# A change to a kernel

A Trainium2 kernel in raw Bass. Each change is traced through the code before it is run; then its result is given, and at the end why.

## The inputs

The reference program's inputs, by name, type and shape:

~~~text
x: float32 [1, 256, 256]
ctx_1024: float32 [1, 4096, 256]
fside_BxSxS2_0: float32 [1, 256, 4096]
mask_BxSxS2_ik1: int32 [1, 256, 4096]
mask_Bx1xS2_bf1: bool [1, 1, 4096]
L0_xattn_wq_k: float32 [256, 256]
L0_xattn_wq_b: float32 [256]
L0_xattn_wk_k: float32 [256, 256]
L0_xattn_wk_b: float32 [256]
L0_xattn_wv_k: float32 [256, 256]
L0_xattn_wv_b: float32 [256]
L0_xattn_wo_k: float32 [256, 256]
L0_xattn_wo_b: float32 [256]
L0_attn_Wq: float32 [256, 256]
L0_attn_Wk: float32 [256, 256]
L0_attn_Wv: float32 [256, 256]
L0_attn_Wo: float32 [256, 256]
L0_ffn_router_w: float32 [256, 8]
L0_ffn_router_b: float32 [8]
L0_ffn_expert_w: float32 [8, 256, 256]
L0_ffn_expert_b: float32 [8, 256]
L1_xattn_wq_kernel: float32 [256, 256]
L1_xattn_wq_bias: float32 [256]
L1_xattn_wk_kernel: float32 [256, 256]
L1_xattn_wk_bias: float32 [256]
L1_xattn_wv_kernel: float32 [256, 256]
L1_xattn_wv_bias: float32 [256]
L1_xattn_wo_kernel: float32 [256, 256]
L1_xattn_wo_bias: float32 [256]
L1_attn_g: float32 [1, 1, 256]
L1_attn_b: float32 [1, 1, 256]
L1_attn_w_qkv: float32 [256, 3072]
L1_attn_w_out: float32 [1024, 256]
L1_attn_b_out: float32 [256]
L1_ffn_Wg: float32 [8, 256]
L1_ffn_W1: float32 [8, 512, 256]
L1_ffn_W2: float32 [8, 256, 512]
L1_ffn_W3: float32 [8, 512, 256]
L2_xattn_Wk: float32 [256, 256]
L2_xattn_bk: float32 [256]
L2_xattn_Wv: float32 [256, 256]
L2_xattn_bv: float32 [256]
L2_xattn_Wq: float32 [256, 256]
L2_xattn_bq: float32 [256]
L2_xattn_Wo: float32 [256, 256]
L2_xattn_bo: float32 [256]
L2_attn_W1: float32 [256, 256]
L2_attn_b1: float32 [256]
L2_attn_W2: float32 [256, 256]
L2_attn_b2: float32 [256]
L2_attn_W3: float32 [256, 256]
L2_attn_b3: float32 [256]
L2_attn_W4: float32 [256, 256]
L2_attn_b4: float32 [256]
L2_ffn_Wg: float32 [8, 256, 256]
L2_ffn_Wu: float32 [8, 256, 256]
L2_ffn_Wd: float32 [8, 256, 256]
L2_ffn_Wr: float32 [256, 8]
L2_ffn_temperature: float32 [1]
L3_xattn_Wq: float32 [256, 256]
L3_xattn_bq: float32 [256]
L3_xattn_Wk: float32 [256, 256]
L3_xattn_bk: float32 [256]
L3_xattn_Wv: float32 [256, 256]
L3_xattn_bv: float32 [256]
L3_xattn_Wo: float32 [256, 256]
L3_xattn_bo: float32 [256]
L3_attn_gamma: float32 [256]
L3_attn_beta: float32 [256]
L3_attn_Wg: float32 [256, 256]
L3_attn_bg: float32 [256]
L3_attn_Wc: float32 [256, 256]
L3_attn_bc: float32 [256]
L3_ffn_w1: float32 [256, 1024]
L3_ffn_b1: float32 [1024]
L3_ffn_w2: float32 [1024, 256]
L3_ffn_b2: float32 [256]
~~~

## The kernel

This version passes the check below. Parts that the changes do not touch are left out, as marked.

~~~python
import math
from contextlib import ExitStack
import concourse.bass as bass
from concourse import mybir
F32 = mybir.dt.float32
BF16 = mybir.dt.bfloat16
I32 = mybir.dt.int32
U32 = mybir.dt.uint32
U8 = mybir.dt.uint8
ALU = mybir.AluOpType
ACT = mybir.ActivationFunctionType
AX = mybir.AxisListType
P = 128
D = 256
NT = 256
QT = NT // P
CT = D // P
KEYS = 4096
KT = KEYS // P
H = 16
HD = D // H
LAYERS = 4
CHUNK = 512
NCHUNK = KEYS // CHUNK
GROUP = 4
NGROUP = KT // GROUP
UNROLL = 4
Q_SCALE = float(HD) ** -0.5
KEYED = 2
SHIELDED = 1
NORM_FILL, FOLD_FILL, TOP_FILL = 16, 6, 28
SOFTMAX_FILL, SCAN_FILL = 12, 12
NEG = -(2.0 ** 100)
E = 8
EPS = 1e-5
PARTS_BESIDE = [3, 2, 2]
PAIRS = [(k, q) for k, n in enumerate(PARTS_BESIDE) for q in range(n)]
R_MAX = 96
R_MASK = R_MAX + 3
ROW_AT = [HD * i for i in range(6)] + [R_MASK + 1]
R_ALL = R_MASK + 1 + HD
K_DONE = 16 * len(PAIRS)
# ... lines 43 to 48 stand in the diff
class Sems:
    def __init__(self, nc, ctx, prefix):
        self.nc, self.prefix, self.made = nc, prefix, {}
        ctx.callback(self.clear)
    def clear(self):
        for sem in self.made.values():
            self.nc.sync.sem_clear(sem)
            self.nc.release_semaphore(sem)
    def __call__(self, name):
        if name not in self.made:
            self.made[name] = self.nc.alloc_semaphore(f"{self.prefix}_{name}")
        return self.made[name]
class Chain:
    def __init__(self, eng, sem):
        self.eng, self.sem, self.n = eng, sem, 0
    def __call__(self, ins):
        self.n += 1
        ins.then_inc(self.sem, 1)
        self.eng.wait_ge(self.sem, self.n)
def wait_apart(eng, sem, value, least):
    value = value if isinstance(value, int) else eng.to_reg(value)
    eng.wait_ge(sem, least)
    eng.wait_ge(sem, value)
class Count:
    def __init__(self):
        self.n = 0
    def next(self):
        self.n += 1
        return self.n - 1
class Core:
    pass
class Stage:
    def __init__(self, S):
        self.S = S
        self.on_sync = self.on_tensor = self.on_scalar = self.on_vector = self.on_gpsimd = lambda eng: None
    def sync(self, f):
        self.on_sync = f
    def tensor(self, f):
        self.on_tensor = f
    def scalar(self, f):
        self.on_scalar = f
    def vector(self, f):
        self.on_vector = f
    def gpsimd(self, f):
        self.on_gpsimd = f
def run_in_turn(nc, first, second, third):
    with nc.Block() as block:
        @block.sync
        def _(sp):
            first.on_sync(sp)
            second.on_sync(sp)
            third.on_sync(sp)
        @block.tensor
        def _(pe):
            first.on_tensor(pe)
            second.on_tensor(pe)
            third.on_tensor(pe)
        @block.scalar
        def _(act):
            first.on_scalar(act)
            second.on_scalar(act)
            third.on_scalar(act)
        @block.vector
        def _(dve):
            first.on_vector(dve)
            second.on_vector(dve)
            third.on_vector(dve)
        @block.gpsimd
        def _(pool):
            first.on_gpsimd(pool)
            second.on_gpsimd(pool)
            third.on_gpsimd(pool)
def norm_dve(c, dve, S, src, dst, n=0):
    for t in range(QT):
        dve.bn_stats(c.stats[:, t, :], src[:, t, :]).then_inc(S("norm_stats"), 1)
    dve.wait_ge(S("norm_stats"), QT * (n + 1))
    for t in range(QT):
        dve.bn_aggr(c.moments[:, t, :], c.stats[:, t, :]).then_inc(S("norm_moments"), 1)
    dve.wait_ge(S("norm_moments"), QT * (n + 1))
    dve.tensor_scalar(c.var[:, :], c.moments[:, :, 1], EPS, None, ALU.add).then_inc(S("norm_var"), 1)
# ... lines 129 to 132 left out
def norm_pool(c, pool, S, n=0):
# ... lines 134 to 136 left out
    for ct in range(CT):
        for t in range(QT):
            ins = pe.transpose(c.ps[:, bank, ct * NT + t * P:ct * NT + (t + 1) * P],
                               src[:, t, ct * P:(ct + 1) * P], c.ident[:, :])
    ins.then_inc(S(name), 1)
def keep_warm(c, pe, n, bank=7):
    for _ in range(n):
        pe.matmul(c.ps[:, bank, :], c.identb[:, :], c.idle[:, :], start=True, stop=True)
def by_tokens_pe(c, pe, out, srcT, w, bias, n_ct=CT):
    for t in range(QT):
        if bias is not None:
            pe.matmul(out[t], c.ones[0:1, 0:P], bias, start=True, stop=False)
        for ct in range(n_ct):
            ins = pe.matmul(out[t], srcT[:, ct, t * P:(t + 1) * P], w[:, ct, :],
                            start=(ct == 0 and bias is None), stop=(ct == n_ct - 1))
    return ins
def add_stream_dve(c, dve, S, bank):
    dve.tensor_tensor(c.x[:, :, :], c.ps[:, bank, :].rearrange("p (t d) -> p t d", t=QT), c.x[:, :, :],
                      ALU.add).then_inc(S("x_added"), 1)
    dve.wait_ge(S("x_added"), 1)
class Operands:
    def __init__(self, c, ctx):
        self.c = c
        self.kop = ctx.enter_context(c.nc.sbuf_tensor("kop", [P, UNROLL, KEYS], BF16))
        self.vraw = ctx.enter_context(c.nc.sbuf_tensor("vraw", [P, UNROLL, KT * HD], F32))
        self.S = Sems(c.nc, ctx, "ops")
    def load_piece(self, eng, l, h, piece):
        u = h % UNROLL
        if piece < len(PAIRS):
            at = ROW_AT[piece]
            eng.dma_start(self.kop[at:at + HD, u, :], self.c.kparts[l, PAIRS[piece][0], HD * h:HD * (h + 1), :])\
               .then_inc(self.S(f"k_loaded{u}"), 16)
        if piece == len(PAIRS):
            eng.dma_start(self.vraw[:, u, :].rearrange("p (n x) -> p n x", n=V_UNITS),
                          self.c.vals[l, :, :].rearrange("p (n h x) -> p n h x", n=V_UNITS, h=H)[:, :, h, :])\
               .then_inc(self.S(f"v_loaded{u}"), 16)
    def load(self, eng, l, h):
        for piece in range(len(PAIRS) + 1):
            self.load_piece(eng, l, h, piece)
    def load_first(self, eng, l):
        for h in range(UNROLL):
            self.load(eng, l, h)
    def load_q(self, eng, sem, heads, pieces):
        for rows, at in pieces:
            eng.dma_start(self.c.qop[at:at + rows.stop - rows.start, heads, :], self.c.qparts[rows, heads, :])\
               .then_inc(sem, 16)
class QueryParts:
    def __init__(self, c, l, rest, qp):
        self.c, self.l, self.rest, self.qp = c, l, rest, qp
    def half(self, tile, mt):
        return tile[:, mt * NT:(mt + 1) * NT]
    def project(self, pe, S, banks):
        c = self.c
        for mt in range(CT):
            for ct in range(CT):
                ins = pe.matmul(c.ps[:, banks[mt], 0:NT], c.wq[:, ct, mt * P:(mt + 1) * P], c.xT[:, ct, :],
                                start=(ct == 0), stop=(ct == CT - 1))
            ins.then_inc(S("q_psum"), 1)
    def first_and_second(self, act, S, banks):
        c = self.c
        for mt in range(CT):
            act.wait_ge(S("q_psum"), mt + 1)
            act.activation(self.half(self.qp[:, 0, :], mt), c.ps[:, banks[mt], 0:NT], ACT.Identity,
                           bias=c.bq[:, self.l, mt:mt + 1]).then_inc(S("q_part0"), 1)
        for mt in range(CT):
            act.wait_ge(S("q_rested"), mt + 1)
            act.activation(self.half(self.qp[:, 1, :], mt), self.half(self.rest, mt), ACT.Copy).then_inc(S("q_part1"), 1)
    def rest_and_third(self, dve, S, banks):
        c = self.c
        for mt in range(CT):
            dve.wait_ge(S("q_part0"), mt + 1)
            dve.scalar_tensor_tensor(out=self.half(self.rest, mt), in0=c.ps[:, banks[mt], 0:NT],
                                     scalar=c.bq[:, self.l, mt:mt + 1], in1=self.half(self.qp[:, 0, :], mt),
                                     op0=ALU.add, op1=ALU.subtract).then_inc(S("q_rested"), 1)
        for mt in range(CT):
            dve.wait_ge(S("q_part1"), mt + 1)
            dve.tensor_tensor(self.half(self.qp[:, 2, :], mt), self.half(self.rest, mt), self.half(self.qp[:, 1, :], mt),
                              ALU.subtract).then_inc(S("q_part2"), 1)
    def store(self, sp, S):
        for part in range(3):
# ... lines 217 to 222 stand in the diff
        self.c.ops.load_q(eng, self.c.ops.S("q_first"), slice(0, UNROLL), Q_BESIDE[2 * half:2 * half + 2])
    def load_rest(self, sp):
        self.c.ops.load_q(sp, self.c.ops.S("q_rest"), slice(UNROLL, H), Q_BESIDE)
def project_context(c):
    nc = c.nc
    NK = CT * NCHUNK
    NV, VSLOTS = V_UNITS, 2
    VB = KT // NV
    PIECE = CHUNK
    PIECES = 2 * QT * KEYS // LAYERS // PIECE
    FIND_AT = 5
    SLOTS, RESTS = 5, 2
    EARLY = 4
    K_BANKS, V_BANKS = (0, 1, 4, 5), (2, 3, 6, 7)
    X_BANK, Q_BANKS = 2, (3, 6)
    units = [(l, n) for l in range(LAYERS) for n in range(NK)]
    units_by = lambda slot, u: 16 * len([i for i in range(u) if i % VSLOTS == slot])
    stored_by = lambda slot, u: 16 * len([i for i in range(u) if i % SLOTS == slot])
    with ExitStack() as ctx:
        S = Sems(nc, ctx, "kv")
        sb = lambda name, shape, dt: ctx.enter_context(nc.sbuf_tensor(name, shape, dt))
        vst = sb("vst", [P, VSLOTS, H, VB, HD], F32)
        ctxT = sb("ctxT", [P, CT, KEYS], F32)
        wk = sb("wk", [P, CT, D], F32)
        wv = sb("wv", [P, CT, D], F32)
        bk = sb("bk", [P, LAYERS, CT], F32)
        bv = sb("bv", [P, 2, D], F32)
        kp = sb("kp", [P, SLOTS, 3, CHUNK], BF16)
        rest = sb("rest", [P, RESTS, CHUNK], F32)
        raw = sb("raw", [P, 2, PIECE], I32)
        q = QueryParts(c, 0, c.gT[:, KT - 2:KT, :].rearrange("p k q -> p (k q)"),
                       c.neg_k[:, KT - 6:KT, :].rearrange("p (s t) q -> p s (t q)", s=3))
        block = ctx.enter_context(nc.Block())
        ctx_v = c.a["ctxT"].rearrange("(t p) k -> p t k", p=P)
        vout = c.vals.rearrange("l p (n h k e) -> l p n h k e", n=NV, h=H, k=VB)
        key_pieces = [m for b in (1, 0) for m in range(KT // 2) if m // 2 % 2 == b]
        def mask_piece(l, i):
            raw_i, n = raw[:, i % 2, :], PIECES * l + i
            if n < 2 * PIECES:
                t, at = n % QT, PIECE * (n // QT)
                cols = slice(at, at + PIECE)
                return c.a["mask"][t * P:(t + 1) * P, cols], raw_i, c.neg_q[:, t, cols]
            first = PIECE // NT * key_pieces[n - 2 * PIECES]
            tiles_k = slice(first, first + PIECE // NT)
            return (c.a["maskT"].rearrange("(k p) q -> p k q", p=P)[:, tiles_k, :],
                    raw_i.rearrange("p (k q) -> p k q", q=NT), c.neg_k[:, tiles_k, :])
        def factor_groups(l):
            return [g for b in (1, 0) for g in range(NGROUP) if g % 2 == b][2 * l:2 * l + 2]
        blind = c.xn[:, 0, :]
        best_seen = c.xn[:, 1, 0:QT * 4].rearrange("p (t i) -> p t i", t=QT)
        most_seen, blind_q = c.xn[:, 1, 16:16 + QT], c.xn[:, 1, 32:32 + QT]
        kept = c.att[:, :, :]
        @block.sync
        def _(sp):
            def load_ctx(j):
                sp.dma_start(ctxT[:, :, j * CHUNK:(j + 1) * CHUNK], ctx_v[:, :, j * CHUNK:(j + 1) * CHUNK])\
                  .then_inc(S(f"ctx_loaded{j}"), 16)
            load_ctx(0)
            sp.dma_start(c.x[:, :, :], c.a["x"].rearrange("(t p) d -> p t d", p=P)).then_inc(S("x_loaded"), 16)
            sp.dma_start(c.bq[:, :, :], c.a["bq4"]).then_inc(S("bias_loaded"), 16)
            sp.dma_start(c.wq[:, :, :], c.a["wq4"][0, :, :].rearrange("(t p) n -> p t n", p=P)).then_inc(S("wq_loaded"), 16)
            for j in range(1, NCHUNK):
                load_ctx(j)
            for l in range(LAYERS):
                for n in range(NK):
                    u = NK * l + n
                    sp.wait_ge(S("k_split"), u + 1)
                    sp.dma_start(c.kparts[l, :, (n // NCHUNK) * P:(n // NCHUNK + 1) * P,
                                          (n % NCHUNK) * CHUNK:(n % NCHUNK + 1) * CHUNK]
                                 .rearrange("s p k -> p s k"), kp[:, u % SLOTS, :, :]).then_inc(S(f"k_stored{u % SLOTS}"), 16)
                    if l == 2 and n == NK - 2:
                        sp.wait_ge(S("blind_found"), 1)
                        for t in range(QT):
                            sp.dma_start(c.blind_row[t * P:(t + 1) * P, :], blind_q[:, t:t + 1]).then_inc(S("blind_stored"), 16)
                    if u == EARLY:
                        q.store(sp, S)
                    if u == 2 * EARLY:
                        q.load_half(sp, S, 0)
                        q.load_half(sp, S, 1)
                        q.load_rest(sp)
                    if l >= 2:
                        for i in range(2):
                            c.ops.load_piece(sp, 0, 2 * (l - 2) + n // (NK // 2), 2 * (n % (NK // 2)) + i)
                for n in range(NV):
                    b = NV * l + n
                    sp.wait_ge(S("v_staged"), KT * l + VB * (n + 1))
                    sp.dma_start(vout[l, :, n, :, :, :], vst[:, b % VSLOTS, :, :, :])\
                      .then_inc(c.ops.S(f"v_stored{b % VSLOTS}"), 16)
# ... lines 311 to 313 left out
                if l == 1:
                    for slot in range(SLOTS):
                        sp.wait_ge(S(f"k_stored{slot}"), stored_by(slot, NK))
                    for slot in range(VSLOTS):
                        sp.wait_ge(c.ops.S(f"v_stored{slot}"), units_by(slot, NV))
                    sp.wait_ge(S("kop_ones"), UNROLL)
# ... lines 320 to 413 left out
        def _(dve):
            dve.memset(c.qop[96:P, :, :], 0.0).then_inc(S("qop_set"), 1)
# ... lines 416 to 449 left out
            for l in range(LAYERS):
# ... lines 451 to 465 left out
                for k in range(KT):
                    v, b = KT * l + k, NV * l + k // VB
                    dve.wait_ge(S("v_psum"), v + 1)
                    if k % VB == 0 and b >= VSLOTS:
                        dve.wait_ge(c.ops.S(f"v_stored{b % VSLOTS}"), 16 * (b // VSLOTS))
# ... lines 471 to 474 left out
        def _(pool):
            pool.memset(c.minus_half[:, :], -0.5).then_inc(S("half_filled"), 1)
            for tile in (c.ident, c.identb):
                pool.memset(tile[:, :], 0.0).then_inc(S("filled"), 1)
            pool.wait_ge(S("filled"), 2)
            for tile in (c.ident, c.identb):
                pool.affine_select(out=tile[:, :], in_=tile[:, :], compare_op=ALU.not_equal, fill=1.0, base=0,
                                   pattern=[[-1, P]], channel_multiplier=1).then_inc(S("placed"), 1)
            pool.wait_ge(S("half_filled"), 1)
            norm_pool(c, pool, S)
            pool.wait_ge(S("wq_loaded"), 16)
            pool.tensor_scalar(c.wq[:, :, :], c.wq[:, :, :], Q_SCALE, None, ALU.mult).then_inc(S("wq_scaled"), 1)
            def third(u):
                pool.wait_ge(S("k_second"), u + 1)
                pool.tensor_tensor(kp[:, u % SLOTS, 2, :], rest[:, u % RESTS, :], kp[:, u % SLOTS, 1, :], ALU.subtract)\
                    .then_inc(S("k_split"), 1)
            for l in range(LAYERS):
                for n in range(NK):
                    third(NK * l + n)
                if l == 0:
                    fill_constants(c, pool, S)
                for i in range(PIECES):
                    pool.wait_ge(S(f"mask_loaded{i % 2}"), 16 * (PIECES // 2 * l + i // 2 + 1))
                    _, src, dst = mask_piece(l, i)
                    pool.tensor_scalar(dst, src, -1.0, -NEG, ALU.add, ALU.mult).then_inc(S("mask_made"), 1)
                    pool.wait_ge(S("mask_made"), PIECES * l + i + 1)
                    if l < 2 and i % 4 == 1:
                        u = 2 * l + i // 4
                        pool.memset(c.ops.kop[96:P, u, :], 1.0).then_inc(S("kop_ones"), 1)
                        pool.wait_ge(S("kop_ones"), u + 1)
def fill_constants(c, pool, S):
    for tile, value in ((c.idle, 1.0), (c.fold, 0.0), (c.ones, 1.0), (c.tri, 0.5), (c.den16, 0.0)):
        pool.memset(tile[:, :], value).then_inc(S("later_filled"), 1)
    pool.wait_ge(S("later_filled"), 5)
    for g in range(4):
        pool.affine_select(out=c.fold[:, :], in_=c.fold[:, :], compare_op=ALU.not_equal, fill=1.0,
                           base=-32 * g, pattern=[[-1, 32]], channel_multiplier=1).then_inc(S("later_placed"), 1)
        pool.wait_ge(S("later_placed"), g + 1)
    for at in (0, 2 * P):
        pool.affine_select(out=c.tri[:, at:at + P], in_=c.tri[:, at:at + P], compare_op=ALU.is_ge, fill=0.0,
                           base=0, pattern=[[1, P]], channel_multiplier=-1).then_inc(S("later_placed"), 1)
    pool.memset(c.den16[:, HD:HD + 1], 1.0).then_inc(S("later_placed"), 1)
    pool.iota(c.count8_i[:, :], pattern=[[1, E]], base=0, channel_multiplier=0).then_inc(S("later_placed"), 1)
    pool.wait_ge(S("later_placed"), 8)
    pool.tensor_copy(c.count8[:, :], c.count8_i[:, :]).then_inc(S("later_placed"), 1)
    pool.wait_ge(S("later_placed"), 9)
def queries(c, l, ctx):
    S = Sems(c.nc, ctx, f"q{l}")
    sb = lambda name, shape, dt: ctx.enter_context(c.nc.sbuf_tensor(f"{name}_q{l}", shape, dt))
    q = QueryParts(c, l, sb("qrest", [P, CT * NT], F32), sb("qp", [P, 3, CT * NT], BF16))
    warm = sb("warm", [P, 1], F32)
    banks = (1, 2)
    blind = sb("blind", [P, NT], BF16) if l == SHIELDED else None
    stage = Stage(S)
    stage.blind = blind
    @stage.vector
    def _(dve):
        norm_dve(c, dve, S, c.x, c.xn)
        dve.memset(c.qop[96:P, :, :], 0.0).then_inc(S("qop_set"), 1)
        q.rest_and_third(dve, S, banks)
        if l == SHIELDED:
            dve.wait_ge(S("masks_summed"), 1)
            dve.tensor_scalar(blind[:, :], c.ps[:, 7, 0:NT], (KEYS - 0.5) * NEG, None, ALU.is_le).then_inc(S("blind_found"), 1)
    @stage.gpsimd
    def _(pool):
        norm_pool(c, pool, S)
    @stage.tensor
    def _(pe):
        if l == SHIELDED:
            for k in range(KT):
                ins = pe.matmul(c.ps[:, 7, 0:NT], c.idle[:, 0:P], c.neg_k[:, k, :], start=(k == 0), stop=(k == KT - 1))
            ins.then_inc(S("masks_summed"), 1)
        else:
            keep_warm(c, pe, NORM_FILL)
        pe.wait_ge(S("norm_done"), QT)
        turn_pe(c, pe, S, c.xn, 0, "x_turned")
        pe.wait_ge(S("xT_ready"), 1)
        q.project(pe, S, banks)
    @stage.scalar
    def _(act):
        act.activation(warm[:, :], c.ones[:, 0:1], ACT.Exp).then_inc(S("table"), 1)
        act.wait_ge(S("x_turned"), 1)
# ... lines 557 to 572 stand in the diff
    SC = QT * NCHUNK
    LAG = 2 if weighted else 4
    NP = 2 * LAG
    AHEAD = 32 if weighted else 24
    FIRST = AHEAD // 2
    ORDER = WEIGHTED_ORDER if weighted else MASKED_ORDER if by_query else PLAIN_ORDER
    SUM_AT, TURN_AT = (1, 1) if weighted else (2, 5) if by_query else (3, 5)
    SHIELD = (2, 5, 7) if l == SHIELDED else ()
    SHARED = (0, 2, 4, 6) if weighted else ()
    RING = 3
    ops, kop, qop, vraw = c.ops, c.ops.kop, c.qop, c.ops.vraw
    S = Sems(nc, ctx, f"att{l}")
    sb = lambda name, shape, dt: ctx.enter_context(nc.sbuf_tensor(f"{name}_a{l}", shape, dt))
    vop = sb("vop", [P, 2, KT, 32], F32)
    prob = sb("prob", [P, NP, GROUP * NT], F32)
    used = sb("used", [P, NP, GROUP * NT], F32) if weighted else prob
    best = sb("best", [P, 2, SC], F32)
    nmax = sb("nmax", [P, 2, QT], F32)
    mrest = sb("mrest", [P, 2, QT], F32)
    mpart = sb("mpart", [P, 2, QT, R_MASK], BF16)
    acc = sb("acc", [P, 2, NT], F32)
    rden = sb("rden", [P, 2, QT], F32)
    dump = sb("dump", [P, 1, CHUNK] if weighted else [P, 2, 2 * CHUNK], BF16) if by_query else None
    if weighted:
        below = sb("below", [P, 2, CHUNK], F32)
        part = sb("part", [P, 4, QT, NGROUP // 2], F32)
        scale = sb("scale", [P, 4, QT, NGROUP // 2], F32)
        product = sb("product", [P, QT, NGROUP // 2], F32)
        pairs = sb("pairs", [P, QT, NGROUP // 4], F32)
        others = sb("others", [P, 2, QT], F32)
        den = sb("den", [P, 2, QT], F32)
    warm = sb("warm", [P, 1], F32)
    stage = Stage(S)
    pair = lambda b: c.ps[:, b:b + 2, :].rearrange("p b n -> p (b n)")
    first_banks = [pair(0), pair(3), pair(5)]
    last_first = [max(n for n in range(FIRST) if n % 3 == r) for r in range(3)]
    st_order = sorted((1, 2), key=lambda r: last_first[r])
    st_bank = lambda n: first_banks[st_order[n % 2]]
    sums_out = c.ps[:, 7, 0:NT]
    turn_out = c.ps[:, 7, NT:2 * NT]
    own = [g for g in range(NGROUP) if weighted and g not in SHARED]
    summed = lambda h, t, j: FIRST + SC // 2 * (h - 2) + len(own) * t + own.index(j) + 1
    shields = lambda n: len(SHIELD) * (n // NGROUP) + SHIELD.index(n % NGROUP)
    @stage.sync
    def _(sp):
        sp.dma_start(c.bo[:, :], c.a["bo4"][l:l + 1, :].to_broadcast((P, D))).then_inc(S("bias"), 16)
        sp.dma_start(c.wo[:, :, :], c.a["wo4"][l, :, :].rearrange("(t p) n -> p t n", p=P)).then_inc(S("wo"), 16)
        if l + 1 < LAYERS:
            if asked is not None:
                sp.wait_ge(asked.S("q_psum"), CT)
            sp.dma_start(c.wq[:, :, :], c.a["wq4"][l + 1, :, :].rearrange("(t p) n -> p t n", p=P))\
              .then_inc(S("wq"), 16)
        if l == 0:
            for slot in range(2):
                sp.wait_ge(ops.S(f"v_stored{slot}"), 16 * V_UNITS * LAYERS // 2)
        for h in range(H - UNROLL):
            sp.wait_ge(S("st_psum"), NGROUP * (h + 1))
            sp.wait_ge(S("v_filled"), h + 1)
            ops.load(sp, l, h + UNROLL)
        if load_next is not None:
            load_next(sp)
        if l == KEYED:
            sp.wait_ge(asked.S("mask_placed"), 16)
    @stage.tensor
    def _(pe):
# ... lines 638 to 644 stand in the diff
                pe.wait_ge(S("s_read"), i - RING + 1)
            elif i < 2:
                pe.wait_ge(S("first_read"), last_first[0] + 1)
            return c.ps[:, i % RING, :]
        def by_queries(out, at):
            h, chunk = at // SC, at % SC
            t, j = chunk // NCHUNK, chunk % NCHUNK
            return pe.matmul(out, qop[0:R_ALL, h, t * P:(t + 1) * P],
                             kop[0:R_ALL, h % UNROLL, j * CHUNK:(j + 1) * CHUNK], start=True, stop=True)
        def by_keys(h, g):
            n = NGROUP * h + g
            if n < 2:
                pe.wait_ge(S("first_read"), last_first[st_order[n]] + 1)
            elif (n - 2) % NGROUP in SHIELD:
                pe.wait_ge(S("bounded"), shields(n - 2) + 1)
            else:
                pe.wait_ge(S("exp_done"), n - 1)
            if g == 0:
                pe.wait_ge(S("max_set"), h + 1)
            for j in range(GROUP):
                k = g * GROUP + j
                added = by_query and g not in SHIELD and g not in own
                ins = pe.matmul(st_bank(n)[:, j * NT:(j + 1) * NT], kop[0:R_ALL, h % UNROLL, k * P:(k + 1) * P],
                                qop[0:R_ALL, h, :], start=(j % 2 == 0), stop=(not added and j % 2 == 1))
                if added and j % 2 == 1:
                    ins = pe.matmul(st_bank(n)[:, (j - 1) * NT:(j + 1) * NT], c.identb[:, :],
                                    c.neg_k[:, k - 1:k + 1, :], start=False, stop=True)
            ins.then_inc(S("st_psum"), 1)
        def sums(n):
            g = n % NGROUP
            pe.wait_ge(S("exp_done"), n + 1)
            for j in range(GROUP):
                pe.matmul(sums_out[32 * j:32 * j + 32, :], c.den16[:, :], prob[:, n % NP, j * NT:(j + 1) * NT],
                          start=(g == 0), stop=False, skip_group_check=True)
        def values(n):
            h, g = n // NGROUP, n % NGROUP
            if g in SHARED:
                pe.wait_ge(S("weighted_pool"), len(SHARED) * h + SHARED.index(g) + 1)
            elif weighted:
                pe.wait_ge(S("weighted"), len(own) * h + own.index(g) + 1)
            elif g in SHIELD:
                pe.wait_ge(S("shielded"), shields(n) + 1)
            else:
                pe.wait_ge(S("exp_done"), n + 1)
            for j in range(GROUP):
                ins = pe.matmul(sums_out[32 * j:32 * j + 32, :], vop[:, h % 2, g * GROUP + j, :],
                                used[:, n % NP, j * NT:(j + 1) * NT], start=(g == 0 and not weighted),
                                stop=(g == NGROUP - 1), skip_group_check=True)
            ins.then_inc(S("pv_psum"), 1)
        def two_values(first):
            for n in (first, first + 1):
                if n % NGROUP == 0:
                    h = n // NGROUP
                    pe.wait_ge(S("v_filled"), h + 1)
                    if h + 1 < H:
                        pe.wait_ge(S("max_set"), h + 2)
                    if h > 0:
                        pe.wait_ge(S("sums_read"), h)
                if weighted and n % NGROUP not in own:
                    sums(n)
            for n in (first, first + 1):
                values(n)
        def turn_max(h):
            pe.wait_ge(S("max_split"), h + 1)
            if h > 1:
                pe.wait_ge(S("sums_read"), h - 1)
            for t in range(QT):
                ins = pe.matmul(turn_out[0:R_MASK, t * P:(t + 1) * P], mpart[:, h % 2, t, :], c.identb[:, :],
                                start=True, stop=True)
            ins.then_inc(S("max_turned"), 1)
        def fold(h):
            bank = ring_bank()
            pe.wait_ge(S("sums_read"), h + 1)
            for t in range(QT):
                ins = pe.matmul(bank[:, t * 32:(t + 1) * 32], acc[:, h % 2, t * P:(t + 1) * P], c.fold[:, :],
                                start=True, stop=True)
            ins.then_inc(S("s_psum"), 1)
        for n in range(FIRST):
            if 2 * n % SC == 0:
                loaded(2 * n // SC)
# ... lines 725 to 731 left out
        for h in range(H):
            at, g, n = SC * h + AHEAD, 0, NGROUP * h - LAG
            for step in ORDER:
                if step == "C":
                    if at < SC * H:
                        if at % SC == 0:
                            loaded(at // SC)
                        by_queries(ring_bank(), at).then_inc(S("s_psum"), 1)
                    at += 1
# ... lines 741 to 757 left out
    def _(act):
        def place_max(h):
            act.wait_ge(S("max_turned"), h + 1)
            act.activation(qop[R_MAX:R_MASK, h, :], turn_out[R_MAX:R_MASK, :], ACT.Copy).then_inc(S("max_set"), 1)
# ... lines 762 to 764 left out
        if asked is None:
            act.activation(warm[:, :], c.ones[:, 0:1], ACT.Exp).then_inc(S("table"), 1)
        def sum_part(h, t, j, lowered, at):
            if h >= 4 and t == 0 and j == own[0]:
                act.wait_ge(S("gathered"), h - 3)
            act.activation(lowered, lowered, ACT.Exp, scale=-1.0, bias=best[:, h % 2, at:at + 1],
                           accum_out=part[:, h % 4, t, own.index(j):own.index(j) + 1]).then_inc(S("summed"), 1)
# ... lines 772 to 788 left out
        for h in range(H):
            at, g = SC * h + AHEAD, 0
            for step in ORDER:
                if step == "C":
                    last = at - 1
# ... lines 794 to 797 left out
                    if at < SC * H:
                        slot_of[at] = slots.next()
                    at += 1
# ... lines 801 to 823 left out
    def _(dve):
# ... lines 825 to 849 left out
        def normalise(h):
# ... lines 851 to 853 left out
            if weighted:
                dve.wait_ge(S("gathered"), h + 1)
                dve.tensor_tensor(den[:, h % 2, :], folded[:, :, HD], others[:, h % 2, :], ALU.add).then_inc(S("den_added"), 1)
                dve.wait_ge(S("den_added"), h + 1)
            dve.reciprocal(rden[:, h % 2, :], den[:, h % 2, :] if weighted else folded[:, :, HD]).then_inc(S("den_inverted"), 1)
            dve.wait_ge(S("den_inverted"), h + 1)
            dve.tensor_tensor(c.att[:, :, HD * h:HD * (h + 1)], folded[:, :, 0:HD],
                              rden[:, h % 2, :].unsqueeze(2).to_broadcast((P, QT, HD)), ALU.mult)\
# ... lines 862 to 877 left out
        for h in range(H):
            at = SC * h + AHEAD
            for step in ORDER:
                if step == "C":
                    if at < SC * H:
                        k = slots.next()
                        chunk = at % SC
# ... lines 885 to 888 left out
                        if weighted and chunk == 0:
                            dve.wait_ge(S("scaled"), QT * (at // SC - 1))
                        if chunk % NCHUNK in own:
                            lowered = below[:, at // 2 % 2, :]
                            if at >= AHEAD + 4:
                                dve.wait_ge(S("summed"), summed(at // SC, chunk // NCHUNK, chunk % NCHUNK) - 2)
                        chunk_max(best[:, at // SC % 2, chunk:chunk + 1], c.ps[:, k % RING, :], chunk // NCHUNK,
                                  chunk % NCHUNK, CHUNK, k, S("s_read"), lowered)
                        if chunk == SC - 1:
                            dve.wait_ge(S("s_read"), k + 1)
                            row_max(at // SC)
                    at += 1
# ... lines 901 to 910 left out
    def _(pool):
        step = Chain(pool, S("max_step"))
        def split(h):
# ... lines 914 to 916 left out
            part = lambda i: mpart[:, h % 2, :, R_MAX + i]
            step(pool.tensor_copy(part(0), nmax[:, h % 2, :]))
            step(pool.tensor_tensor(mrest[:, h % 2, :], nmax[:, h % 2, :], part(0), ALU.subtract))
            step(pool.tensor_copy(part(1), mrest[:, h % 2, :]))
            pool.tensor_tensor(part(2), mrest[:, h % 2, :], part(1), ALU.subtract).then_inc(S("max_split"), 1)
        def fill(h):
            u = h % UNROLL
            pool.wait_ge(ops.S(f"v_loaded{u}"), 16 * (H // UNROLL * l + h // UNROLL + 1))
            if h > 1:
                pool.wait_ge(S("pv_psum"), NGROUP * (h - 1))
            pool.tensor_copy(vop[:, h % 2, :, 0:HD], vraw[:, u, :].rearrange("p (k e) -> p k e", e=HD))\
# ... lines 928 to 939 left out
        def gather(h):
# ... lines 941 to 943 left out
            gather_step(pool.tensor_tensor(product[:, :, :], part[:, h % 4, :, :], scale[:, h % 4, :, :], ALU.mult))
# ... lines 945 to 947 left out
        def find_seen(i, g):
            pool.tensor_scalar(seen(g), seen(g), 0.0, None, ALU.is_equal).then_inc(S("seen_found"), 1)
            pool.wait_ge(S("seen_found"), 2 * i + 1)
            pool.tensor_tensor(seen(g), seen(g), asked.blind[:, :].unsqueeze(1).to_broadcast((P, GROUP, NT)), ALU.add)\
# ... lines 952 to 960 left out
        pool.memset(vop[:, :, :, HD:32], 0.0).then_inc(S("cleared"), 1)
        pool.wait_ge(S("cleared"), 2)
        pool.memset(vop[:, :, :, HD:HD + 1], 0.0 if weighted else 1.0).then_inc(S("cleared"), 1)
        pool.wait_ge(S("cleared"), 3)
        fill(0)
        if l == SHIELDED:
            pool.wait_ge(asked.S("blind_found"), 1)
# ... lines 968 to 972 left out
        if asked is not None:
            pool.wait_ge(asked.S("norm_done"), QT)
# ... lines 975 to 999 left out
    S = Sems(c.nc, ctx, f"o{l}")
# ... lines 1001 to 1020 left out
def turn_act(c, act, S, bank=0, n=0):
# ... lines 1022 to 1037 left out
        self.S = Sems(c.nc, ctx, "taylor_w")
# ... lines 1039 to 1046 left out
def taylor(c, weights):
    nc = c.nc
    G = H // 4
    with ExitStack() as ctx:
        S = Sems(nc, ctx, "taylor")
# ... lines 1052 to 1062 left out
        def _(sp):
            c.ops.load_first(sp, 1)
        @block.gpsimd
        def _(pool):
            norm_pool(c, pool, S)
            pool.memset(vop[:, :, :, HD:32], 0.0).then_inc(S("vop_zero"), 1)
            pool.wait_ge(S("vop_zero"), 1)
            pool.memset(vop[:, :, :, HD:HD + 1], 1.0).then_inc(S("vop_ones"), 1)
        @block.tensor
        def _(pe):
# ... lines 1073 to 1086 left out
            def scores(g):
                for j in range(4):
# ... lines 1089 to 1091 left out
                    rows = slice(32 * j, 32 * j + HD)
# ... lines 1093 to 1132 left out
        def _(act):
# ... lines 1134 to 1137 left out
            act.activation(vop[:, :, :, 0:HD].rearrange("p t h e -> p (t h) e"),
                           c.ps[:, 5, :].rearrange("p (n e) -> p n e", e=HD), ACT.Copy).then_inc(S("v_ready"), 1)
# ... lines 1140 to 1152 left out
        def _(dve):
# ... lines 1154 to 1157 left out
            def normalise(g):
                dve.wait_ge(S("turned_back"), g + 1)
                folded = c.ps[:, 5, 0:QT * P].rearrange("p (t j e) -> p t j e", t=QT, j=4)
                link(dve.tensor_scalar(den[:, :, :], folded[:, :, :, HD], 1e-12, None, ALU.add))
                link(dve.reciprocal(den[:, :, :], den[:, :, :]))
                dve.tensor_tensor(c.att[:, :, 64 * g:64 * g + 64].rearrange("p t (j e) -> p t j e", j=4),
                                  folded[:, :, :, 0:HD], den[:, :, :].unsqueeze(3).to_broadcast((P, QT, 4, HD)),
# ... lines 1165 to 1182 left out
        self.S = Sems(c.nc, ctx, "first_w")
# ... lines 1184 to 1199 left out
        S = Sems(nc, ctx, "first")
# ... lines 1201 to 1296 left out
def turn_scaled_act(c, act, S, scales, gb, bank=0):
# ... lines 1298 to 1311 left out
        self.S = Sems(c.nc, ctx, "frames_w")
# ... lines 1313 to 1323 left out
def frames(c, weights, load_next):
# ... lines 1325 to 1329 left out
    with ExitStack() as ctx:
        S = Sems(nc, ctx, "frames")
# ... lines 1332 to 1355 left out
        def _(sp):
# ... lines 1357 to 1359 left out
            c.ops.load_first(sp, KEYED)
            sp.wait_ge(S("neg_made"), 1)
            sp.dma_start(c.ops.kop[R_MASK:R_MASK + 1, :, :],
                         neg_row[0:1, :].unsqueeze(1).to_broadcast((1, UNROLL, KEYS))).then_inc(S("mask_placed"), 16)
            sp.wait_ge(S("mask_placed"), 16)
# ... lines 1365 to 1608 left out
class ChosenExperts:
# ... lines 1610 to 1612 left out
        self.S = Sems(c.nc, ctx, "choose")
# ... lines 1614 to 1616 left out
    def load_group(self, sp, n, w, g, name):
        src = self.c.a[f"e_w{n}"].rearrange("e (t p) n -> p (e t) n", p=P)
        half = src.shape[1] // 2
        sp.dma_start(w[:, E // 2 * g:E // 2 * (g + 1), :, :].rearrange("p e t n -> p (e t) n"),
                     src[:, g * half:(g + 1) * half, :]).then_inc(self.S(f"{name}{g}"), 16)
# ... lines 1622 to 1625 left out
def experts_choose(c, weights):
    nc = c.nc
    w1, S = weights.w1, weights.S
    HIDDEN = weights.HIDDEN
    HT = HIDDEN // P
    PLACES = NT // E
# ... lines 1632 to 1635 left out
    with ExitStack() as ctx:
# ... lines 1637 to 1653 left out
        place = sb("place", [P, PLACES], F32)
# ... lines 1655 to 1671 left out
        def _(pool):
# ... lines 1673 to 1677 left out
            pool.tensor_scalar(place[:, :], place_f[:, :], 0.5, None, ALU.mult).then_inc(S("place"), 1)
            pool.wait_ge(S("place"), 1)
# ... lines 1680 to 1769 left out
        def _(dve):
# ... lines 1771 to 1793 left out
            dve.wait_ge(S("place"), 1)
            link(dve.tensor_tensor(here[:, :, :, :], by_place(two(1)),
                                   place[:, :].unsqueeze(1).unsqueeze(1).to_broadcast((P, QT, E, PLACES)), ALU.is_equal))
# ... lines 1797 to 1811 left out
        self.S = Sems(c.nc, ctx, "plain_w")
# ... lines 1813 to 1824 left out
def plain_attention(c, weights):
    nc = c.nc
    SCALE = D ** -0.5
    with ExitStack() as ctx:
        S = Sems(nc, ctx, "plain")
# ... lines 1830 to 1843 left out
        def _(sp):
            c.ops.load_first(sp, 3)
# ... lines 1846 to 1930 left out
        self.S = Sems(c.nc, ctx, "zone_w")
# ... lines 1932 to 1947 left out
        S = Sems(nc, ctx, "zone")
# ... lines 1949 to 2031 left out
        self.S = Sems(c.nc, ctx, "last_w")
# ... lines 2033 to 2041 left out
        a, S = self.c.a, self.S
# ... lines 2043 to 2053 left out
        S = Sems(nc, ctx, "gru")
# ... lines 2055 to 2136 left out
        S = Sems(nc, ctx, "ffn")
# ... lines 2138 to 2179 left out
def program(nc, a, out, steps=None):
    ctx = ExitStack()
    with ctx:
# ... lines 2183 to 2209 left out
        c.qparts = nc.dram_tensor("qparts", (3 * HD, H, NT), BF16).ap()
        c.blind_row = nc.dram_tensor("blind_row", (NT, 1), F32).ap()
        c.vals = nc.dram_tensor("vals", (LAYERS, P, KT * D), F32).ap()
        c.ops = Operands(c, ctx)
        steps = 12 if steps is None else steps
        with ExitStack() as early:
            c.gT = early.enter_context(nc.sbuf_tensor("gT", [P, KT, NT], F32))
            for_frames = FrameWeights(c, early)
            with ExitStack() as masks:
# ... lines 2219 to 2221 left out
                with nc.sbuf_tensor("qop0", [P, H, NT], BF16) as c.qop:
# ... lines 2223 to 2249 left out
        store(c, out)
def cross(c, l, by_query, weighted, load_next=None):
    with ExitStack() as ctx:
        asked = None
        if l > 0:
            c.qop = ctx.enter_context(c.nc.sbuf_tensor(f"qop{l}", [P, H, NT], BF16))
            asked = queries(c, l, ctx)
        attended = attend(c, l, by_query, weighted, ctx, asked, load_next)
        added = project_out(c, l, ctx, attended)
        run_in_turn(c.nc, asked or Stage(None), attended, added)
def store(c, out):
    nc = c.nc
    with ExitStack() as ctx:
        S = Sems(nc, ctx, "end")
        block = ctx.enter_context(nc.Block())
        @block.sync
        def _(sp):
            sp.dma_start(out.rearrange("(t p) d -> p t d", p=P), c.x[:, :, :]).then_inc(S("stored"), 16)
            sp.wait_ge(S("stored"), 16)
# ... lines 2269 to 2280 left out
def lay_out(inputs, np):
# ... lines 2282 to 2290 left out
    turned_heads = lambda a: np.ascontiguousarray(a.reshape(*a.shape[:-1], H, HD).swapaxes(-1, -2).reshape(a.shape))
# ... lines 2292 to 2300 left out
    for w in "qk":
        spaced = np.zeros((D, H, 32), np.float32)
        spaced[:, :, :HD] = i[f"L0_attn_W{w}"].T.reshape(D, H, HD)
# ... lines 2304 to 2332 left out
~~~

## The check

Each version is built for the chip and then run in the instruction-level simulator with its race detector on. The run must end, and the outputs must be finite and agree with the reference within bounds. A version can fail by a data race, a semaphore race, a deadlock, NaN or inf, wrong values, a read of memory that it has not written, or a refusal by the build. The simulator fills memory that was never written with NaN and refuses most reads of bytes that still belong to an earlier tile. The race detector takes semaphore waits and drains, with what follows from them, as order. Queue order serves between TensorE's matmuls and transposes, except in the row-tile case below; on another engine it does not order a compute instruction's write after an earlier compute instruction's read, whatever the distance. It also counts as data races, when nothing orders them, two engines on one PSUM bank and 32-partition quadrant, reads included; two matmuls from different row tiles of one tiling mode into one bank and quadrant; and two Pool instructions in which different Q7 cores both read or both write the same 16 partitions, the cores being counted from each operand's start partition. A wait on an engine's compute instruction covers its earlier compute instructions. Most reads of SBUF or PSUM bytes last written under another tensor's name are refused, padding included.

## Change 1, to the kernel above

~~~diff
--- before.py
+++ after.py
@@ -43,6 +43,8 @@
 V_UNITS = 4
 Q_BESIDE = [(slice(0, 48), 0), (slice(0, 32), 48), (slice(0, 16), 80), (slice(16, 32), R_MASK + 1)]
 Q_DONE = 16 * len(Q_BESIDE)
+Q_PLACES = [(0, 48, 80), (16, 64, R_MASK + 1), (32,)]
+Q_PLACED = 16 * CT * 7
 WEIGHTED_ORDER = "WK CCK C V C T C WK CCK C V F C WKK CCC V C KK W CCC V".replace(" ", "")
 MASKED_ORDER = "CCK CCK CCK CVV CCK KCCKF CKCT KCCC VV".replace(" ", "")
 PLAIN_ORDER = "CCKCKCCV CCKCKCV CKCCT KF CKCCKC VV".replace(" ", "")
@@ -217,6 +219,14 @@
             sp.wait_ge(S(f"q_part{part}"), CT)
             sp.dma_start(self.c.qparts.rearrange("(s t e) h q -> s (e h) t q", s=3, t=CT)[part, :, :, :],
                          self.qp[:, part, :].rearrange("p (t q) -> p t q", t=CT)).then_inc(S("q_stored"), 16)
+    def place(self, eng, S, part):
+        eng.wait_ge(S("qop_set"), 1)
+        for t in range(CT):
+            eng.wait_ge(S(f"q_part{part}"), t + 1)
+            for at in Q_PLACES[part]:
+                eng.dma_start(self.c.qop[at + HD // CT * t:at + HD // CT * (t + 1), :, :],
+                              self.half(self.qp[:, part, :], t))\
+                   .then_inc(self.c.ops.S("q_first"), 16)
     def load_half(self, eng, S, half):
         eng.wait_ge(S("qop_set"), 1)
         eng.wait_ge(S("q_stored"), 48)
@@ -557,16 +567,15 @@
         act.activation(c.xT[:, :, :], c.ps[:, 0, :].rearrange("p (t n) -> p t n", t=CT), ACT.Copy)\
            .then_inc(S("xT_ready"), 1)
         q.first_and_second(act, S, banks)
-        q.load_half(act, S, 1)
+        q.place(act, S, 1)
     @stage.sync
     def _(sp):
         if l == KEYED:
             sp.wait_ge(S("qop_set"), 1)
             sp.dma_start(c.qop[R_MASK:R_MASK + 1, :, :], c.ops.kop[R_MAX:R_MAX + 1, 0, :]
                          .rearrange("o (h q) -> o h q", h=H)).then_inc(S("mask_placed"), 16)
-        q.store(sp, S)
-        q.load_half(sp, S, 0)
-        q.load_rest(sp)
+        q.place(sp, S, 0)
+        q.place(sp, S, 2)
     return stage
 def attend(c, l, by_query, weighted, ctx, asked, load_next):
     nc = c.nc
@@ -638,7 +647,9 @@
         slots = Count()
         def loaded(h):
             pe.wait_ge(ops.S(f"k_loaded{h % UNROLL}"), K_DONE * (H // UNROLL * l + h // UNROLL + 1))
-            pe.wait_ge(ops.S("q_first" if h < UNROLL else "q_rest"), Q_DONE * (l + 1))
+            pe.wait_ge(ops.S("q_first"), Q_DONE + Q_PLACED * l)
+            if l == 0 and h >= UNROLL:
+                pe.wait_ge(ops.S("q_rest"), Q_DONE)
         def ring_bank():
             i = slots.next()
             if i >= RING:
~~~

### Trace

1. The diff, hunk by hunk.
 - Constants: `Q_PLACES` gives destination row starts in `qop` for each query part; `Q_PLACED = 16 * CT * 7` = 224.
 - `QueryParts.place`: DMAs straight from `qp` to `c.qop`, incrementing `ops.S("q_first")`, behind `qop_set` and `q_part{part}`.
 - `queries`: the Scalar queue runs `place(act, S, 1)` in place of a `load_half`; the sync queue runs `place` for parts 0 and 2 in place of `store`, `load_half`, `load_rest`. The DRAM tensor `qparts` is left to layer 0.
 - `attend.loaded`: the wait on `q_first` becomes `Q_DONE + Q_PLACED * l` for every head; `q_rest` is waited on only for `l == 0 and h >= UNROLL`.

2. Rows. `R_MAX` = 96, `R_MASK` = 99, `R_ALL` = 100 + 16 = 116. The old `Q_BESIDE` puts `qparts` rows 0..47 at 0, rows 0..31 at 48, rows 0..15 at 80, and rows 16..31 at 100. By part that is part 0 at 0, 48, 80; part 1 at 16, 64, 100; part 2 at 32. `Q_PLACES = [(0, 48, 80), (16, 64, R_MASK + 1), (32,)]` is the same list. Rows 0..95 and 100..115 are each written once.

3. Is the element order the same? The old store views `qparts` as `"(s t e) h q -> s (e h) t q"`: with s = 3, t = 2, e = 8, so `qp` partition p is 16e + h, and half t of part s goes to row 16s + 8t + e, head h. The new destination for t = 0, at = 16 is rows 16..23, all 16 heads, 256 queries, shape [8, 16, 256]. The source is `self.half(self.qp[:, part, :], t)`, [128, 256]. Walked in order, source partition 16e + h is the (e, h) block of the destination: p = 0 goes to row 16, head 0; p = 17 to row 17, head 1; p = 127 to row 23, head 15. For t = 1 the start is at + 8 and the columns are 256..511. The last placement, part 2 at 32, t = 1, fills rows 40..47. Values agree with the old route.

4. Is the DMA legal? Both sides hold 32768 BF16 elements, so there is no cast, and a DMA from sync or Scalar may be plain. The Trainium skill's DMA page states that an SBUF-side pattern takes its partition from dim 0 only and that partition steps in later dims mis-address. Here the source keeps all 128 partitions in dim 0, and the destination has 8 partitions in dim 0 with head and query steps inside the row. Neither breaks that rule. The destination row is 16 * 256 * 2 = 8192 bytes, contiguous; the source run is 512 bytes.

5. The two sides have different shapes, [8, 16, 256] against [128, 256]. Does that stop it? The same page chooses the engine count as the largest k dividing both slowest dims, and describes a DMA whose two sides' dims are split differently, so the transfer itself is a matched stream: here k = 8 divides both 8 and 128. About 64 source runs of 512 bytes per 4 KiB-scale share is nowhere near 65,535 descriptors. The printed lines do not show what the builder's own shape check asks; other DMAs in the kernel are written with equal shapes. This stays a residual doubt, with no printed line that turns it into a refusal.

6. Does `place` read `qp` before it is written? Part 0: ACT writes half mt with `.then_inc(S("q_part0"), 1)`; sync waits `t + 1`, so half 0 needs the first activation and half 1 the second. Part 1: ACT writes with `q_part1`, and the same queue waits on it before issuing its DMA, which covers the write rather than leaning on queue order. Part 2: DVE increments `q_part2` per half in order, and sync waits 1, then 2. All increments of each name come from one engine, and ScalarE and VectorE queues are strict FIFO, so value 1 can only be the first half.

7. Can the DMA writes meet other writes in `qop`? DVE sets rows 96..127 with `dve.memset(c.qop[96:P, :, :], 0.0).then_inc(S("qop_set"), 1)`. Each `place` begins with `eng.wait_ge(S("qop_set"), 1)`, ordering the copy into 100..115 after it. The KEYED copy goes to row 99 alone. `place_max` writes 96..98. No overlaps remain between the placements themselves, as step 2 shows.

8. Counts on `q_first`. Layer 0 is filled by `load_half` 0 and 1 in `project_context`: 4 DMAs, 64 = `Q_DONE`. Each later layer issues 3 * 2 on sync for part 0, 3 * 2 on Scalar for part 1, 1 * 2 on sync for part 2: 14 DMAs, 224 = `Q_PLACED`. Waits: l = 0, 64; l = 1, 288; l = 2, 512; l = 3, 736. Each wait asks for the complete total, so the interleaving of the two queues cannot satisfy it early: short of one DMA the count stays below. The next layer's increments lie in a later `nc.Block()`, so they cannot fill a count still waited on.

9. Heads 4..15 formerly waited on `q_rest`. Now one placement carries all heads (`:` in the head dim), and `loaded(0)` already waits for all 14. In layer 0 heads 4..15 still come from `load_rest`, 4 DMAs, 64 on `q_rest`; `if l == 0 and h >= UNROLL: pe.wait_ge(ops.S("q_rest"), Q_DONE)` keeps that order.

10. Does removing `q_stored` strand a wait? `q_stored` is waited on only in `load_half`, now called only in `project_context`, where `q.store(sp, S)` precedes it at u = 4 and the loads come at u = 8. In layers 1..3 neither side remains.

11. Deadlock? Sync waits `qop_set`, `q_part0` 1 and 2, then `q_part2` 1 and 2. DVE's memset follows `norm_dve` and precedes `rest_and_third`, needing nothing from sync's placements. `q_part0` needs `q_psum` from the PE, `q_part1` needs `q_rested`, `q_part2` needs `q_part1`. ACT issues its placement after `first_and_second`, so both `q_part1` counts are already under way. In layer 1 DVE's `masks_summed` wait comes after all parts, and the PE sums the masks before projecting. No cycle.

12. Lifetimes. `qp` is a tensor of the layer's own `ctx`; its DMA reads finish before the PE passes `loaded(0)`, inside the block. `qop{l}` rows 0..115 are all written under that name: the placements, the memset, the maxima. The by-query matmul `qop[0:R_ALL, ...]` reads after the `q_first` wait, which follows `qop_set`. No read of unwritten rows.

13. Weighing. Map, counts, ordering and lifetimes all close. The riskiest new access is the [128, 256] to [8, 16, 256] copy across partitions; its order is closed by `eng.wait_ge(S(f"q_part{part}"), t + 1)` before it and `pe.wait_ge(ops.S("q_first"), Q_DONE + Q_PLACED * l)` after it. The unequal shapes leave a small chance of a build refusal. The forecast is a pass.

Verdict before the run: it passes the check (chance of passing: 82 in 100).

### Result

The version failed with a data race.

~~~text
RaceCondition: Single-core race (core 0)
READ(qop2) without proper synchronization with prior op WRITE(qop2) that updates q2_mask_placed to 16, but this READ only waited on q2_mask_placed >= 0 since its last clear or decrement (17 increments before that are not counted). The prior op is SDMA packets on HWDGE queue of SP (qSPDynamicHW) engines 0,1,2,3,4,5,6,7,8,9,10,11,12,13,14,15 (#437 on engine 0).
Prior Instruction I-13141 :  SP DMACopy wait:S[q2_qop_set]>=1 out=[dt.bfloat16@qop2_set+405504:[[4096, 1], [256, 16], [1, 256]]] in=[dt.bfloat16@kop_set+1572864:[[16384, 1], [256, 16], [1, 256]]] queue=qSPDynamicHW mode=Copy oob_is_err=True cce_op=AluOpType.bypass single_packet=False ant_dge_precooked=False  update:S[q2_mask_placed]+=16
Current Instruction I-13344 :  PE Matmult wait:S[ops_q_first]>=512 out=[dt.float32@ps_set:[[4096, 128], [1, 512]]] in=[dt.bfloat16@kop_set:[[16384, 116], [1, 512]], dt.bfloat16@qop2_set:[[4096, 116], [1, 128]]] start_tensor_calc=True stop_tensor_calc=True tile_size=(128, 128) tile_position=(0, 0) 
~~~

## Trying a fix

The message says PE reads `qop2` rows 0 to 115 after `ops_q_first` >= 512 with nothing awaited on `q2_mask_placed`, although SP's earlier DMA writes row 99. That row has 16 head blocks, so the copy runs on engines 0 to 15. No PE wait names its semaphore; the only one, in `attend`, stands on sync. The replaced `load_half` copies had 48 or 32 rows on their destination side, so their increments could come behind the row-99 writes on all 16 engines. Each `place` copy has 8 rows and uses at most 8 engines; its other increments follow no data. The set-off is `q.place(sp, S, 0)` replacing the loads. The repair must order PE after `mask_placed` 16. `loaded` is the place: every read follows it, and sync stays free.

~~~diff
--- before.py
+++ after.py
@@ -649,4 +649,6 @@
             pe.wait_ge(ops.S(f"k_loaded{h % UNROLL}"), K_DONE * (H // UNROLL * l + h // UNROLL + 1))
             pe.wait_ge(ops.S("q_first"), Q_DONE + Q_PLACED * l)
+            if l == KEYED:
+                pe.wait_ge(asked.S("mask_placed"), 16)
             if l == 0 and h >= UNROLL:
                 pe.wait_ge(ops.S("q_rest"), Q_DONE)
~~~

One DMA raises `mask_placed` in layer 2, and 16 means that all its shares have landed, so each score matmul now follows the row-99 write. The copy needs only `qop_set`, which needs nothing from the attention matmuls, so no cycle arises. Layers 1 and 3 have no such copy and take row 99 from the memset. The remaining risk is another order that the wider copies supplied, which this early race hid; a pass is expected. Chance of passing: 88 in 100.

The patched version passed the check.

The run confirms that ordering PE's reads behind `mask_placed` removes the reported race and that no deadlock follows; the patched version was not run on a chip. The patch cures the fault and keeps all of `place`. The wait is repeated at each `loaded` call in layer `KEYED`, where the first would do. It gives up only starting the score matmuls before row 99 has landed. Waiting on sync before `q.place(sp, S, 0)` would also serve, but would hold up the placements. The reading before the patch gave the replaced `load_half` copies 48 or 32 rows; that holds for `load_half(sp, S, 0)` only. The two of `load_half(act, S, 1)` had 16 rows each, which also gives k = 16. The cover is lost because every `place` copy on sync has 8 rows, and not through `q.place(sp, S, 0)` alone.

## Why change 1 failed

The deciding rule is on the Trainium skill's DMA page: a semaphore increment lands only after that SDMA engine's earlier writes, across its queues, and on HWDGE only a DMA's k engines post one. Before the change `q.store`, with 128 partitions, also had k = 16, so `q_stored` as well as the loads covered every engine. By that rule `q_first` no longer covers the row-99 copy on engines 8 to 15; whether a chip could read the row before its copy lands was not measured.

The trace in hindsight. Step 7 named the row 99 copy but asked only whether writes overlap, never who orders its readers. Step 12 then listed "the placements, the memset, the maxima" as the writers of rows 0..115 and left that copy out; the `q_first` wait was taken to cover the whole read.

Step 5 already held the deciding number, "here k = 8 divides both 8 and 128", and used it only for shape legality. Set beside the mask copy's 16-head outer dim and the DMA page's warning that completion is not FIFO per issuing engine, it shows the lost cover. Step 10 checked whether removing `q_stored` stranded a wait, not what order `q_stored` had carried. Step 13's "Map, counts, ordering and lifetimes all close" is therefore false for the ordering.

Step 5's "About 64 source runs" is also wrong: 128 runs of 512 bytes over 8 engines give 16 each, 8 KiB. The row map, the element order and the 64, 288, 512, 736 waits recount correctly.

To carry over. When DMAs on an HWDGE queue are replaced by ones whose slowest dims differ on either side, recompute k, the largest count up to 16 that divides both: an earlier DMA with no wait of its own may have been ordered only because the old ones posted on every engine it used. For each reader, list every writer of the rows and the semaphore that covers it.
